# A change to a kernel

A Trainium2 kernel in raw Bass. Each change is traced through the code before it is run; then its result is given, and at the end why.

## The inputs

From the reference program:

~~~python
kernel_name = 'mk_perceiver_d1_seqx_r4_5a2f39'
~~~

The reference program's inputs, by name, type and shape:

~~~text
x: float32 [2, 256, 512]
ctx_2048: float32 [2, 4096, 512]
itok_BxS_0_1023: int32 [2, 256]
L0_xattn_W_kvc: float32 [512, 128]
L0_xattn_W_dq: float32 [512, 192]
L0_xattn_W_uq: float32 [192, 2048]
L0_xattn_W_qr: float32 [192, 1024]
L0_xattn_W_uk: float32 [128, 2048]
L0_xattn_W_kr: float32 [128, 64]
L0_xattn_W_uv: float32 [128, 2048]
L0_xattn_W_o: float32 [2048, 512]
L0_attn_Wq: float32 [512, 1024]
L0_attn_Wk: float32 [512, 512]
L0_attn_Wv: float32 [512, 512]
L0_attn_Wo: float32 [1024, 512]
L0_ffn_w_gate: float32 [1408, 512]
L0_ffn_w_up: float32 [1408, 512]
L0_ffn_w_down: float32 [512, 1408]
L0_ffn_up_reorder_index: int32 [512]
L0_ffn_down_reorder_index: int32 [1408]
~~~

## The kernel

This version passes the check below. Parts that the changes do not touch are left out, as marked.

~~~python
from contextlib import ExitStack
import numpy as np
import concourse.bass as bass
from concourse import mybir
F32 = mybir.dt.float32
BF16 = mybir.dt.bfloat16
I32 = mybir.dt.int32
U32 = mybir.dt.uint32
ALU = mybir.AluOpType
ACT = mybir.ActivationFunctionType
AX = mybir.AxisListType
P = 128
B, S, D = 2, 256, 512
# ... lines 14 to 16 left out
DC = D // P
H, HD, KVC, QC, R = 16, 128, 128, 192, 64
QLO, QHI = P, QC - P
LOOKBACK = 8
WIN = LOOKBACK + 1
GQ = P // H
NG = P // GQ
GK = WIN * GQ
GN = 96
XSCALE = 1.0 / float(np.sqrt(np.float32(HD + R)))
NEG = -1e30
NH, NKV, AD = 16, 8, 64
# ... lines 29 to 31 left out
VW = 66
FI = 1408
NB = FI // P
FCH = [(0, 3), (3, 3), (6, 3), (9, 2)]
NCH = len(FCH)
FW = 3 * P
NPC = NB + D // P
THALF = [(0, 6), (6, 5)]
ROUND = 1.5 * 2.0 ** 14
# ... lines 41 to 47 stand in the diff
class Banks:
    def __init__(self, tensors, done, read):
        self.tensors, self.done, self.read = tensors, done, read
        self.n, self.n_done, self.n_read = 0, [0] * len(tensors), [0] * len(tensors)
        self.slots = {}
    def take(self, key):
        assert key not in self.slots, key
        i = self.n % len(self.tensors)
        self.n += 1
        free = (self.read[i], self.n_read[i])
        self.n_done[i] += 1
        self.n_read[i] += 1
        s = Slot(self.tensors[i], free, (self.done[i], self.n_done[i]), (self.read[i], self.n_read[i]))
        self.slots[key] = s
        return s
class Own:
    def __init__(self, sem):
        self.sem, self.n = sem, 0
    def inc(self, ins):
        self.n += 1
        ins.then_inc(self.sem, 1)
def on_act(kind, i):
    return i % 2 == 0
def units(i):
# ... lines 72 to 77 stand in the diff
    def __init__(self, nc, at):
        self.nc, self.at = nc, at
    def put(self, name, shape, dt=F32):
        size = int(np.prod(shape[1:])) * (2 if dt == BF16 else 4)
        t = self.nc.alloc_sbuf_tensor_at(name, shape, dt, offset=self.at)
        self.at += (size + 31) // 32 * 32
        return t
def build(nc, a, out):
    with ExitStack() as es:
        T, A, V, G, SP = nc.tensor, nc.scalar, nc.vector, nc.gpsimd, nc.sync
        def sem(name):
            return es.enter_context(nc.semaphore(name))
        banks = Banks([es.enter_context(nc.psum_tensor(f"ps{i}", [P, 512], F32)) for i in range(7)],
                      [sem(f"s_ps_done{i}") for i in range(7)], [sem(f"s_ps_read{i}") for i in range(7)])
        obank = Banks([es.enter_context(nc.psum_tensor("psO", [P, 512], F32))], [sem("s_po_done")], [sem("s_po_read")])
        at, ot_at = banks.slots, obank.slots
        m = Arena(nc, (nc.sbuf_base + 31) // 32 * 32)
        ident, identb = m.put("ident", [P, P]), m.put("identb", [P, P], BF16)
        x1, tab = m.put("x1", [P, NT * D]), m.put("tab", [P, NT * P])
        half, st = m.put("half", [P, 1]), m.put("st", [P, 12])
        hN, hT = m.put("hN", [P, D]), m.put("hT", [P, D])
        segi = m.put("segi", [P, NT], I32)
# ... lines 100 to 111 stand in the diff
        vo = m.put("vo", [P, H * D])
        wqr_lo, wqr_hi = m.put("wqr_lo", [P, H * R]), m.put("wqr_hi", [P, H * R])
        wdq, wkvc, wkr = m.put("wdq", [P, DC * QC]), m.put("wkvc", [P, DC * KVC]), m.put("wkr", [P, 2 * R])
        pat, mtmp = m.put("pat", [P, 2 * GK]), m.put("mtmp", [P, 2 * GK])
        msk, eg = m.put("msk", [P, GN], BF16), m.put("eg", [P, NG * P], BF16)
        at_tiles = m.at
        kn = m.put("kn", [P, NG * KVC])
        pt = [m.put(f"pt{i}", [P, 4 * P]) for i in range(2)]
        pr = [m.put(f"pr{i}", [P, 4 * GK]) for i in range(4)]
# ... lines 121 to 125 left out
        kc, kr = m.put("kc", [P, NG * GK + GN - GK]), m.put("kr", [P, NG * GK + GN - GK])
        rtT = m.put("rtT", [P, WIN * P])
        qa, qr, qn = (m.put(n, [P, P * H]) for n in ("qa", "qr", "qn"))
# ... lines 129 to 131 left out
        wset = [dict(uq_lo=m.put(f"uq_lo{s}", [P, HG * HD]), uq_hi=m.put(f"uq_hi{s}", [QHI, HG * HD]),
                     uk=m.put(f"uk{s}", [KVC, HG * HD]), uv=m.put(f"uv{s}", [KVC, HG * HD]),
                     wo=m.put(f"wo{s}", [HD, HG * D])) for s in range(2)]
# ... lines 135 to 138 left out
        xf, xm, xq, xqT = m.put("xf", [P, D]), m.put("xm", [P, D], BF16), m.put("xq", [P, D], BF16), m.put("xqT", [P, D], BF16)
        ot = m.put("ot", [P, D])
        assert m.at <= at_fold
        m = Arena(nc, at_fold)
        wao = m.put("wao", [P, 8 * D])
        assert m.at <= at_vo
        m = Arena(nc, at_vo)
        qwg, qwu = m.put("qwg", [P, DC * FI], BF16), m.put("qwu", [P, DC * FI], BF16)
        qwd = m.put("qwd", [P, NB * D], BF16)
        wsg, wsu, wsd = m.put("wsg", [P, FI]), m.put("wsu", [P, FI]), m.put("wsd", [P, D])
        tm = m.put("tm", [P, FI], BF16)
# ... lines 150 to 154 left out
        tqT = m.put("tqT", [P, FI], BF16)
# ... lines 156 to 159 left out
        qT, kT = [m.put(f"qT{i}", [P, NKV * P]) for i in range(2)], [m.put(f"kT{i}", [P, NKV * P]) for i in range(3)]
        v1 = [m.put(f"v{i}", [P, NKV * VW]) for i in range(NT)]
        g, t = [m.put(f"g{i}", [P, FW]) for i in range(2)], m.put("t", [P, FI])
        tq = m.put("tq", [P, FI], BF16)
# ... lines 164 to 167 left out
        qrows = nc.dram_tensor("q_rows", (FI, 2 * D), BF16).ap()
        qdown = nc.dram_tensor("q_down", (D, FI), BF16).ap()
        scales = nc.dram_tensor("q_scales", (2 * NB + D // P, P), F32).ap()
        ld = {n: sem("s_ld_" + n) for n in (
# ... lines 172 to 178 stand in the diff
        s_var_s, s_rstd_s, s_hN_s = sem("s_var_s"), sem("s_rstd_s"), sem("s_hN_s")
        s_var_f, s_rstd_f, s_xf = sem("s_var_f"), sem("s_rstd_f"), sem("s_xf")
        s_idx, s_eg, s_zero, s_msk, s_qn = sem("s_idx"), sem("s_eg"), sem("s_zero"), sem("s_msk"), sem("s_qn")
# ... lines 182 to 188 stand in the diff
        def take(key, ring=banks):
            ps = ring.take(key)
            if ps.free[1]:
                T.wait_ge(*ps.free)
            return ps
        def by_hq(buf, h0, n):
            return buf[:].rearrange("p (q h) -> p h q", h=H)[:, h0:h0 + n, :]
        def matmuls(parts):
            for o, terms in parts:
                for n, (l, rh) in enumerate(terms):
                    ins = T.matmul(o, l, rh, start=n == 0, stop=n == len(terms) - 1)
            return ins
        def pe_head_transposes(h):
            s, e, r = h // HG % 2, h % HG * HD, h // HG // 2 + 1
            ps = take(("tr", h))
            for k, o, n in (("uq_lo", 0, P), ("uq_hi", P, QHI), ("uk", QC, P), ("uv", QC + P, P)):
                if h % HG == 0:
                    T.wait_ge(ld_w[s][k], 16 * r)
                ins = T.transpose(ps.t[:, o:o + n], wset[s][k][:, e:e + HD], ident[0:n, 0:n])
            ins.then_inc(ps.done[0], 1)
        def pe_head_fold(h):
            s, e, r = h // HG % 2, h % HG * D, h // HG // 2 + 1
            t = tw[h % 2]
            pg = take(("g", h))
# ... lines 213 to 215 left out
            pv = take(("vo", h))
            if h % HG == 0:
                T.wait_ge(ld_w[s]["wo"], 16 * r)
            matmuls([(pv.t[:], [(t[:, QC + P:QC + 2 * P], wset[s]["wo"][:, e:e + D])])]).then_inc(pv.done[0], 1)
        def pe_h_transpose(key, made, no):
            ps = take(key)
            T.wait_ge(made, no + 1)
            for k in range(DC):
                ins = T.transpose(ps.t[:, k * P:(k + 1) * P], hN[:, k * P:(k + 1) * P], ident[:])
            ins.then_inc(ps.done[0], 1)
        def pe_window_transposes(ti, s):
            for jj in range(3):
                ps = take(("wt", ti, 3 * s + jj))
                for k in range(DC):
                    o = (3 * s + jj) * D + k * P
                    ins = T.transpose(ps.t[:, k * P:(k + 1) * P], cg[:, o:o + P], ident[:])
                ins.then_inc(ps.done[0], 1)
        def pe_key_latents(ti, s):
            ps = take(("kl", ti, s))
# ... lines 235 to 239 left out
        def pe_output_projection(ti):
            po = take(("xo", ti), obank)
# ... lines 242 to 244 left out
            matmuls([(po.t[:], [(ov[:, h, :], vo[:, h * D:(h + 1) * D]) for h in range(H)])]).then_inc(po.done[0], 1)
        def pe_cross(ti):
# ... lines 247 to 257 left out
            for s in range(3):
                ps = take(("rt", ti, s))
                for jj in range(3):
                    ins = T.transpose(ps.t[:, jj * P:(jj + 1) * P], rt[:, (3 * s + jj) * P:(3 * s + jj + 1) * P], ident[:])
                ins.then_inc(ps.done[0], 1)
            pq = take(("qc", ti))
# ... lines 264 to 272 left out
            for n in range(2):
                ps = take(("qr", ti, n))
# ... lines 275 to 277 left out
            for n in range(4):
                ps = take(("qa", ti, n))
# ... lines 280 to 284 left out
            for s in range(3):
                ps = take(("kr", ti, s))
                T.wait_ge(*at["kl", ti, s].read)
                matmuls([(ps.t[:, 0:3 * P], [(wkr[:], kc[:, s * 3 * P:(s + 1) * 3 * P])])]).then_inc(ps.done[0], 1)
            for n in range(4):
                ps = take(("qT", ti, n))
                T.wait_ge(s_qn, 2 * ti + n // 2 + 1)
                for i in range(4):
# ... lines 293 to 298 stand in the diff
                T.wait_ge(*at["kr", ti, s].read)
            T.wait_ge(s_msk, ti + 1)
            if ti == 0:
                T.wait_ge(s_eg, 1)
                T.wait_ge(s_zero, 1)
            for n in range(4):
                ps = take(("sc", ti, n))
                matmuls([(ps.t[:, i * GN:(i + 1) * GN],
                          [(eg[:, g * P:(g + 1) * P], msk[:]),
# ... lines 308 to 318 stand in the diff
                pe_output_projection(ti - 1)
            for n in range(4):
                T.wait_ge(*at["kn", ti, n].read)
            pe_weights_transposed(ti, 0)
            for n in range(4):
                if n < 3:
                    pe_weights_transposed(ti, n + 1)
                ps = take(("oc", ti, n))
                T.wait_ge(*at["pT", ti, n].read)
                q = pt[n % 2]
                matmuls([(ps.t[:, i * P:(i + 1) * P], [(kn[:, (4 * n + i) * P:(4 * n + i + 1) * P],
                                                        q[:, i * P:(i + 1) * P])]) for i in range(4)]).then_inc(ps.done[0], 1)
        def pe_weights_transposed(ti, n):
            ps = take(("pT", ti, n))
            T.wait_ge(s_prob, 4 * ti + n + 1)
            for i in range(4):
                ins = T.transpose(ps.t[0:GK, i * P:(i + 1) * P], pr[n][:, i * GK:(i + 1) * GK], ident[:])
            ins.then_inc(ps.done[0], 1)
        def pe_project_queries(i, n):
            ps = take(("sq", i, n))
# ... lines 339 to 344 left out
        def pe_project_keys(i):
            ps = take(("sk", i))
# ... lines 347 to 349 left out
        def pe_project_values(i):
            ps = take(("sv", i))
# ... lines 352 to 354 left out
        def pe_project_transposes(i):
            for n in range(2):
                ps = take(("sqT", i, n))
                T.wait_ge(s_sn, 3 * i + n + 1)
                for j in range(4):
                    ins = T.transpose(ps.t[:, j * P:(j + 1) * P], sn[:, (4 * n + j) * P:(4 * n + j + 1) * P], ident[:])
                ins.then_inc(ps.done[0], 1)
            T.wait_ge(s_sn, 3 * i + 3)
            for n in range(2):
                ps = take(("skT", i, n))
                for j in range(4):
                    ins = T.transpose(ps.t[:, j * P:(j + 1) * P], kn2[:, (4 * n + j) * P:(4 * n + j + 1) * P], ident[:])
                ins.then_inc(ps.done[0], 1)
# ... lines 368 to 371 left out
        def pe_scores(i, u):
# ... lines 373 to 376 left out
            ps = [take(("s", i, u, r)) for r in range(REP)]
            ends = [None, None]
            for n, (kh, kt) in enumerate(unit_blocks(i, u)):
                for r in range(REP):
                    h = slice(r * AD, (r + 1) * AD)
                    ends[r] = T.matmul(ps[r].t[:, n * P:(n + 1) * P], kT[kt % 3][h, kh * P:(kh + 1) * P],
                                       qT[i % 2][h, kh * P:(kh + 1) * P], start=True, stop=True, tile_position=(r * AD, 0))
            for r in range(REP):
                ends[r].then_inc(ps[r].done[0], 1)
        def pe_values(i, u):
# ... lines 387 to 393 left out
            for pair in range(khs[0] // 2, khs[-1] // 2 + 1):
                y = take(("y", i, pair))
# ... lines 396 to 399 left out
        def pe_attention_out(i):
            for n in range(2):
                ps = take(("yT", i, n))
                T.wait_ge(*at["y", i, 3].read)
                for j in range(4):
                    ins = T.transpose(ps.t[:, j * P:(j + 1) * P], yn[:, (4 * n + j) * P:(4 * n + j + 1) * P], ident[:])
                ins.then_inc(ps.done[0], 1)
            ps = take(("so", i))
# ... lines 408 to 411 left out
            matmuls([(ps.t[:], [(yT[:, k * P:(k + 1) * P], wao[:, k * D:(k + 1) * D]) for k in range(8)])]).then_inc(ps.done[0], 1)
        def pe_ffn_in(i):
            ps = take(("xq", i))
            T.wait_ge(s_xq, i + 1)
            pb = ps.t[:].bitcast(BF16)
            for k in range(DC):
                ins = T.transpose(pb[:, k * P:(k + 1) * P], xq[:, k * P:(k + 1) * P], identb[:])
            ins.then_inc(ps.done[0], 1)
            for c in range(NCH):
                o, n = chunk(c)
                for key, qw in (("pg", qwg), ("pu", qwu)):
                    ps = take((key, i, c))
                    T.wait_ge(*at["xq", i].read)
                    if i == 0 and c == 0:
                        T.wait_ge(ld["qwg" if key == "pg" else "qwu"], 16 * DC)
                    matmuls([(ps.t[:, 0:n], [(xqT[:, k * P:(k + 1) * P], qw[:, k * FI + o:k * FI + o + n])
                                             for k in range(DC)])]).then_inc(ps.done[0], 1)
        def pe_ffn_out(i):
            for n, (o, blocks) in enumerate(THALF):
                ps = take(("tq", i, n))
                T.wait_ge(s_tq, 2 * i + n + 1)
                pb = ps.t[:].bitcast(BF16)
                for j in range(blocks):
                    ins = T.transpose(pb[:, j * P:(j + 1) * P], tq[:, (o + j) * P:(o + j + 1) * P], identb[:])
                ins.then_inc(ps.done[0], 1)
            po = take(("pd", i), obank)
            if i == 0:
                T.wait_ge(ld["qwd"], 16 * NB)
            for n in range(2):
                T.wait_ge(*at["tq", i, n].read)
            matmuls([(po.t[:], [(tqT[:, k * P:(k + 1) * P], qwd[:, k * D:(k + 1) * D]) for k in range(NB)])]).then_inc(po.done[0], 1)
        def tensor_program():
            T.wait_ge(ld["ident"], 16)
# ... lines 445 to 513 left out
        def copy_out(dst, ps, src):
            A.wait_ge(*ps.done)
            A.activation(dst, src, ACT.Copy).then_inc(ps.read[0], 1)
        def act_cross(ti):
            for m in range(9):
                if on_act("wt", m):
                    cb = ct[(3 * ti + m // 3) % 2]
                    if 3 * ti + m // 3 >= 2:
                        c0 = 3 * ti + m // 3 - 2
                        A.wait_ge(*at["kl", c0 // 3, c0 % 3].done)
# ... lines 524 to 529 stand in the diff
                    ps = at["rt", ti, s]
                    if ti:
                        A.wait_ge(*at["kr", ti - 1, s].read)
                    copy_out(rtT[:].rearrange("p (g j q) -> p j g q", g=NG, j=WIN)[:, 3 * s:3 * s + 3], ps,
                             ps.t[:, 0:3 * P].rearrange("p (j g q) -> p j g q", j=3, g=NG))
            pq = at["qc", ti]
# ... lines 536 to 576 stand in the diff
        def act_project_values(i):
            ps = at["sv", i]
            copy_out(v1[i][:].rearrange("p (h w) -> p h w", w=VW)[:, :, 0:AD], ps, ps.t[:].rearrange("p (h d) -> p h d", h=NKV))
        def act_project_transposes(i):
            if i >= 2:
                A.wait_ge(*at["s", i - 2, units(i - 2) - 1, 1].done)
            copy_out(qT[i % 2][:, 0:512], at["sqT", i, 0], at["sqT", i, 0].t[:])
            if i >= 3:
                A.wait_ge(*at["s", i - 2, units(i - 2) - 1, 1].done)
            copy_out(kT[i % 3][:, 0:512], at["skT", i, 0], at["skT", i, 0].t[:])
        def act_unit(i, u):
# ... lines 588 to 594 left out
            for r in range(REP):
                ps = at["s", i, u, r]
                A.wait_ge(*ps.done)
                A.activation(x[:, r * 512:(r + 1) * 512], ps.t[:], ACT.Tanh, scale=ASCALE / SOFTCAP).then_inc(ps.read[0], 1)
            for r in range(REP):
                A.wait_ge(*at["s", i, u, r].read)
            A.activation(x[:], x[:], ACT.Exp, scale=SOFTCAP).then_inc(s_px, 1)
        def act_attention_out(i):
            if i:
                A.wait_ge(*at["so", i - 1].done)
            copy_out(yT[:, 0:512], at["yT", i, 0], at["yT", i, 0].t[:])
        def act_x_magnitude(i):
            A.wait_ge(s_xtop, i + 1)
            act.inc(A.activation(xf[:], xf[:], ACT.Copy, scale=xs[:, 2:3]))
# ... lines 609 to 611 left out
            A.activation(xm[:], xf[:], ACT.Abs, scale=2.0 ** 20).then_inc(s_xmag, 1)
        def act_x_transposed(i):
            if i:
                A.wait_ge(*at["pu", i - 1, NCH - 1].done)
            copy_out(xqT[:], at["xq", i], at["xq", i].t[:].bitcast(BF16)[:, 0:D])
# ... lines 617 to 621 left out
        def act_t_magnitude(i):
# ... lines 623 to 625 left out
            for o, blocks in THALF:
                e = slice(o * P, (o + blocks) * P)
                act.inc(A.activation(t[:, e], t[:, e], ACT.Copy, scale=ts[:, 1:2]))
                A.wait_ge(act.sem, act.n)
                A.activation(tm[:, e], t[:, e], ACT.Abs, scale=2.0 ** 20).then_inc(s_tmag, 1)
        def act_t_transposed(i):
            if i:
                A.wait_ge(*ot_at["pd", i - 1].done)
            for n, (o, blocks) in enumerate(THALF):
                ps = at["tq", i, n]
                copy_out(tqT[:, o * P:(o + blocks) * P], ps, ps.t[:].bitcast(BF16)[:, 0:blocks * P])
        def scalar_program():
            for h in range(H):
# ... lines 639 to 641 left out
                copy_out(tw[h % 2][:], ps, ps.t[:, 0:2 * P + QC])
# ... lines 643 to 645 left out
            A.wait_ge(*at["kn", NT - 1, 3].done)
# ... lines 647 to 693 left out
        def copy_in(dst, ps, src):
            V.wait_ge(*ps.done)
            V.tensor_copy(dst, src).then_inc(ps.read[0], 1)
        def dve_layer_norm(xin, st, hN, var, rstd, made, no):
            dve.inc(V.bn_stats(st[:, 0:6], xin))
            V.wait_ge(dve.sem, dve.n)
            dve.inc(V.bn_aggr(st[:, 6:8], st[:, 0:6]))
            V.wait_ge(dve.sem, dve.n)
            V.tensor_scalar(st[:, 8:9], st[:, 7:8], EPS, None, ALU.add).then_inc(var, 1)
            V.wait_ge(rstd, no + 1)
            V.tensor_scalar(hN[:], xin, st[:, 6:7], st[:, 9:10], ALU.subtract, ALU.mult).then_inc(made, 1)
# ... lines 705 to 715 left out
        def dve_output_projection(ti):
            xin, po = x1[:, ti * D:(ti + 1) * D], ot_at["xo", ti]
            V.wait_ge(*po.done)
            V.tensor_tensor(xin, po.t[:], xin, ALU.add).then_inc(po.read[0], 1)
        def dve_indices():
            V.wait_ge(ld["segi"], 16)
            V.wait_ge(ld["bstart"], 16)
            dve.inc(V.tensor_copy(seg[:], segi[:]))
            V.wait_ge(dve.sem, dve.n)
            dve.inc(V.tensor_scalar(beg[:], seg[:], -float(LOOKBACK), 0.0, ALU.add, ALU.max))
            V.wait_ge(dve.sem, dve.n)
            dve.inc(V.tensor_scalar(beg[:], beg[:], float(LK - WIN), None, ALU.min))
            V.wait_ge(dve.sem, dve.n)
            V.tensor_tensor(idxc[:], beg[:], bstart[:], ALU.add).then_inc(s_idx, 1)
            V.tensor_copy(idxr[:], beg[:]).then_inc(s_idx, 1)
            dve.inc(V.tensor_tensor(upos[:], seg[:], beg[:], ALU.subtract))
            V.wait_ge(ld["ident"], 16)
            V.tensor_copy(eg[:].rearrange("p (q h) -> p q h", h=H), ident[:].unsqueeze(2).to_broadcast([P, P, H])).then_inc(s_eg, 1)
        def dve_cross(ti):
            for s in range(4):
                if s == 1:
                    xin = x1[:, ti * D:(ti + 1) * D]
# ... lines 738 to 742 left out
                if s < 3:
                    for m in range(3 * s, 3 * s + 3):
                        if not on_act("wt", m):
# ... lines 746 to 749 left out
                            copy_in(ct[(3 * ti + s) % 2][:].rearrange("p (k j q) -> p k j q", k=DC, j=3)[:, :, m % 3, :], ps,
                                    ps.t[:].rearrange("p (k q) -> p k q", k=DC))
                if s:
                    ps = at["kl", ti, s - 1]
                    if ti:
# ... lines 755 to 761 stand in the diff
                V.wait_ge(*at["sc", ti - 1, 3].done)
            uc = upos[:, ti:ti + 1]
            V.tensor_scalar(mtmp[:, 0:GK], pat[:, GK:], uc, NEG, ALU.is_gt, ALU.mult)
            dve.inc(V.tensor_scalar(mtmp[:, GK:], pat[:, GK:], uc, -float(LOOKBACK), ALU.subtract, ALU.is_lt))
            V.wait_ge(dve.sem, dve.n)
            dve.inc(V.scalar_tensor_tensor(mtmp[:, GK:], mtmp[:, GK:], NEG, mtmp[:, 0:GK], ALU.mult, ALU.add))
            V.wait_ge(dve.sem, dve.n)
            if ti == 0:
                V.wait_ge(s_zero, 1)
            V.tensor_tensor(msk[:, 0:GK], mtmp[:, GK:], pat[:, 0:GK], ALU.add).then_inc(s_msk, 1)
            for s in range(3):
                if not on_act("rt", s):
                    ps = at["rt", ti, s]
                    copy_in(rtT[:].rearrange("p (g j q) -> p j g q", g=NG, j=WIN)[:, 3 * s:3 * s + 3], ps,
# ... lines 776 to 778 left out
            for n in range(2):
                if 2 * ti + n:
                    V.wait_ge(s_qn, 2 * ti + n)
                dve_rope(at["qr", ti, n], 8, tab[:, ti * P:ti * P + AD], tab[:, ti * P + AD:ti * P + 2 * AD], ra, rb, s_rot)
            for n in range(4):
# ... lines 784 to 790 stand in the diff
                V.wait_ge(*ps.done)
                rv = rtT[:, s * 3 * P:(s + 1) * 3 * P]
                V.tensor_tensor(kr[:, s * 3 * P:(s + 1) * 3 * P], ps.t[:, 0:3 * P], rv, ALU.mult).then_inc(ps.read[0], 1)
            for n in range(4):
# ... lines 795 to 800 stand in the diff
                pv = p[:].rearrange("p (g k) -> p g k", g=4)
                if ti:
                    V.wait_ge(*at["pT", ti - 1, n].done)
                V.wait_ge(*ps.done)
# ... lines 805 to 820 stand in the diff
                if ti:
                    V.wait_ge(*ot_at["xo", ti - 1].done)
                ps = at["oc", ti, n]
# ... lines 824 to 858 stand in the diff
            else:
                V.wait_ge(*at["hT", NT - 1].done)
            dve_layer_norm(x1[:, i * D:(i + 1) * D], st_s, hN, s_var_s, s_rstd_s, s_hN_s, i)
# ... lines 862 to 867 left out
        def dve_project_transposes(i):
            if i >= 2:
                V.wait_ge(*at["s", i - 2, units(i - 2) - 1, 1].done)
            copy_in(qT[i % 2][:, 512:1024], at["sqT", i, 1], at["sqT", i, 1].t[:])
            copy_in(kT[i % 3][:, 512:1024], at["skT", i, 1], at["skT", i, 1].t[:])
        def dve_values(i, pair):
# ... lines 874 to 878 left out
            dve.inc(V.reciprocal(rd[:], y.t[:, AD:AD + (2 * REP - 1) * VW + 1:VW]))
# ... lines 880 to 882 left out
        def dve_attention_out(i):
            if i:
                V.wait_ge(*at["so", i - 1].done)
            copy_in(yT[:, 512:1024], at["yT", i, 1], at["yT", i, 1].t[:])
        def dve_attention_add(i):
            ps, xo = at["so", i], x1[:, i * D:(i + 1) * D]
            V.wait_ge(*ps.done)
            V.tensor_tensor(xo, ps.t[:], xo, ALU.add).then_inc(ps.read[0], 1)
        def dve_x_norm(i):
# ... lines 892 to 894 left out
            dve_layer_norm(x1[:, i * D:(i + 1) * D], st_f, xf, s_var_f, s_rstd_f, s_xf, i)
# ... lines 896 to 899 left out
            dve.inc(V.tensor_reduce(xs[:, 0:1], xf[:], AX.X, ALU.max, apply_absolute_value=True))
            V.wait_ge(dve.sem, dve.n)
            dve.inc(V.reciprocal(xs[:, 1:2], xs[:, 0:1]))
            dve.inc(V.tensor_scalar(xs[:, 3:4], xs[:, 0:1], -1.0 / FP8_MAX, None, ALU.mult))
            V.wait_ge(dve.sem, dve.n - 1)
            V.tensor_scalar(xs[:, 2:3], xs[:, 1:2], FP8_MAX, None, ALU.mult).then_inc(s_xtop, 1)
        def dve_x_round(i):
            V.wait_ge(s_xmag, i + 1)
            dve.inc(V.scalar_tensor_tensor(xf[:], xm[:], ROUND, xf[:], ALU.max, ALU.add))
# ... lines 909 to 911 left out
            V.scalar_tensor_tensor(xq[:], xm[:], ROUND, xf[:], ALU.max, ALU.subtract).then_inc(s_xq, 1)
        def dve_gate_scale(i, c):
            o, n = chunk(c)
            ps = at["pg", i, c]
            if i == 0 and c == 0:
                V.wait_ge(ld["wsg"], 16)
                V.wait_ge(*at["kn", NT - 1, 3].done)
# ... lines 919 to 930 left out
        def dve_gate(i, c):
# ... lines 932 to 934 left out
            dve.inc(V.tensor_tensor(t[:, o:o + n], t[:, o:o + n], g[c % 2][:, 0:n], ALU.mult))
            V.wait_ge(dve.sem, dve.n)
            dve.inc(V.tensor_reduce(tops[:, c:c + 1], t[:, o:o + n], AX.X, ALU.max, apply_absolute_value=True))
# ... lines 938 to 944 left out
        def dve_t_top(i):
# ... lines 946 to 949 left out
            dve.inc(V.tensor_reduce(ts[:, 0:1], tops[:], AX.X, ALU.max))
            V.wait_ge(dve.sem, dve.n)
            dve.inc(V.reciprocal(ts[:, 3:4], ts[:, 0:1]))
            dve.inc(V.tensor_scalar(ts[:, 2:3], ts[:, 0:1], -1.0 / FP8_MAX, None, ALU.mult))
            V.wait_ge(dve.sem, dve.n - 1)
            V.tensor_scalar(ts[:, 1:2], ts[:, 3:4], FP8_MAX, None, ALU.mult).then_inc(s_ttop, 1)
        def dve_t_round(i):
            if i:
                V.wait_ge(*at["tq", i - 1, 1].done)
            for n, (o, blocks) in enumerate(THALF):
                e = slice(o * P, (o + blocks) * P)
                V.wait_ge(s_tmag, 2 * i + n + 1)
                dve.inc(V.scalar_tensor_tensor(t[:, e], tm[:, e], ROUND, t[:, e], ALU.max, ALU.add))
                V.wait_ge(dve.sem, dve.n)
                V.scalar_tensor_tensor(tq[:, e], tm[:, e], ROUND, t[:, e], ALU.max, ALU.subtract).then_inc(s_tq, 1)
        def dve_finish(i):
            po, xin = ot_at["pd", i], x1[:, i * D:(i + 1) * D]
# ... lines 967 to 973 left out
            V.tensor_tensor(ot[:], ot[:], xin, ALU.add).then_inc(s_ot, 1)
        def vector_program():
            dve_indices()
            V.wait_ge(ld["ident"], 16)
            V.tensor_copy(identb[:], ident[:]).then_inc(s_identb, 1)
            V.wait_ge(s_zero, 1)
            for h in range(H):
# ... lines 981 to 985 left out
                copy_in(vo[:, h * D:(h + 1) * D], ps, ps.t[:])
# ... lines 987 to 1058 left out
        def pool_rstd(st, var, rstd, no):
            G.wait_ge(var, no + 1)
            G.tensor_tensor(st[:, 9:10], st[:, 8:9], half[:], ALU.pow).then_inc(rstd, 1)
        def pool_gather(ti):
            if ti == 0:
                G.wait_ge(s_idx, 2)
            else:
                G.wait_ge(*at["wt", ti - 1, 8].done)
            G.indirect_dma_start(cg[:], None, a["ctx"].rearrange("b s d -> (b s) d"),
                                 bass.IndirectOffsetOnAxis(ap=idxc[:, ti:ti + 1], axis=0)).then_inc(ld["cg"], 16)
            if ti:
                G.wait_ge(*at["rt", ti - 1, 2].done)
            G.indirect_dma_start(rt[:], None, a["ktab"],
                                 bass.IndirectOffsetOnAxis(ap=idxr[:, ti:ti + 1], axis=0)).then_inc(ld["rt"], 16)
        def pool_rope(ps, dst, ra_, rb_, first, rot, made):
            av = ra_[:].rearrange("p (h d) -> p h d", h=8)
            bv = rb_[:].rearrange("p (h d) -> p h d", h=8)
            G.wait_ge(rot, 2 * first)
            G.wait_ge(*ps.read)
            G.tensor_tensor(dst.rearrange("p (h c d) -> p h c d", h=8, c=2), av.unsqueeze(2).to_broadcast([P, 8, 2, AD]),
                            bv.unsqueeze(2).to_broadcast([P, 8, 2, AD]), ALU.add).then_inc(made, 1)
        def pool_cross(ti):
# ... lines 1081 to 1110 stand in the diff
            bv = sbb[j % 2][:].rearrange("p (h d) -> p h d", h=8)
            ps = at["sk", i] if n == 2 else at["sq", i, n]
            G.wait_ge(s_srot, 2 * j + 2)
            G.wait_ge(*ps.read)
            if n == 2:
                if i:
                    G.wait_ge(*at["skT", i - 1, 1].done)
                G.tensor_tensor(kn2[:].rearrange("p (h c d) -> p h c d", h=8, c=2), av.unsqueeze(2).to_broadcast([P, 8, 2, AD]),
                                bv.unsqueeze(2).to_broadcast([P, 8, 2, AD]), ALU.add).then_inc(s_sn, 1)
            else:
                if i:
                    G.wait_ge(*at["sqT", i - 1, n].done)
                G.tensor_tensor(sn[:, n * 512:(n + 1) * 512], sa[j % 2][:], sbb[j % 2][:], ALU.add).then_inc(s_sn, 1)
        def pool_mask(i, u):
            no = unit_no(i, u)
            G.wait_ge(s_px, no + 1)
            if no == 0:
                G.wait_ge(ld["tri"], 16)
            if i % TPB:
                x = px[no % 3][:].rearrange("p (h k q) -> p h k q", k=2, q=P)[:, :, 1, :]
                G.tensor_tensor(x, x, tri[:].unsqueeze(1).to_broadcast([P, 4, P]), ALU.mult).then_inc(s_tri, 1)
            else:
                x = px[no % 3][:].rearrange("p (h q) -> p h q", q=P)
                G.tensor_tensor(x, x, tri[:].unsqueeze(1).to_broadcast([P, 8, P]), ALU.mult).then_inc(s_tri, 1)
        def gpsimd_program():
            G.memset(half[:], -0.5)
            pool_gather(0)
            G.memset(g_hi[:], 0.0)
            G.memset(wqr_hi[:], 0.0)
            G.memset(msk[:], 0.0).then_inc(s_zero, 1)
            G.wait_ge(*at["vo", H - 1].read)
            G.memset(kn[:], 0.0)
            for t in pt:
                G.memset(t[:], 0.0)
            for t in (kc, kr):
                ins = G.memset(t[:, NG * GK:], 0.0)
# ... lines 1147 to 1152 stand in the diff
            G.wait_ge(*at["kn", NT - 1, 3].done)
            for v in v1:
                ins = G.memset(v[:].rearrange("p (x w) -> p x w", w=VW)[:, :, AD:], 1.0)
            ins.then_inc(s_v1, 1)
# ... lines 1157 to 1181 left out
            pool_mask(3, 0)
            pool_mask(3, 1)
            pool_mask(3, 2)
            pool_rstd(st_f, s_var_f, s_rstd_f, 2)
# ... lines 1186 to 1202 stand in the diff
            SP.dma_start(bstart[:], a["bstart"]).then_inc(ld["bstart"], 16)
            SP.dma_start(di[:], a["d_idx"].rearrange("(c p) -> p c", p=P)).then_inc(ld["di"], 16)
            for g in range(H // HG):
# ... lines 1206 to 1222 left out
            SP.wait_ge(s_zero, 1)
# ... lines 1224 to 1228 left out
            SP.wait_ge(*at["rt", NT - 1, 2].done)
            SP.dma_start(wv[:].rearrange("p (k n) -> p k n", k=DC), a["Wv"].rearrange("(k p) n -> p k n", p=P)).then_inc(ld["wv"], 16)
            sp_piece(12)
            SP.wait_ge(*at["qa", NT - 1, 3].done)
            SP.dma_start(wao[:].rearrange("p (k n) -> p k n", k=8), a["Wo"].rearrange("(k p) n -> p k n", p=P)).then_inc(ld["wao"], 16)
            sp_piece(13)
            sp_piece(14)
            SP.wait_ge(put_wb, 16 * NPC)
            SP.dma_start(wq[:].rearrange("p (k n) -> p k n", k=DC), a["Wq"].rearrange("(k p) n -> p k n", p=P)).then_inc(ld["wq"], 16)
            SP.wait_ge(s_wsc, NPC)
            SP.dma_start(scales.rearrange("c p -> p c"), wsc[:]).then_inc(put_sc, 16)
            SP.wait_ge(*ot_at["xo", NT - 1].done)
            SP.dma_start(tri[:], a["tri"]).then_inc(ld["tri"], 16)
            for k in range(DC):
                SP.dma_start_transpose(qwg[:, k * FI:(k + 1) * FI], qrows[:, k * P:(k + 1) * P]).then_inc(ld["qwg"], 16)
            for k in range(DC):
                SP.dma_start_transpose(qwu[:, k * FI:(k + 1) * FI], qrows[:, D + k * P:D + (k + 1) * P]).then_inc(ld["qwu"], 16)
            for k in range(NB):
                SP.dma_start_transpose(qwd[:, k * D:(k + 1) * D], qdown[:, k * P:(k + 1) * P]).then_inc(ld["qwd"], 16)
            SP.wait_ge(put_sc, 16)
            sv = scales[0:2 * NB, :].rearrange("(c g) p -> g c p", g=2)
            SP.dma_start(wsg[:].rearrange("p (c q) -> p c q", c=NB), sv[0:1].to_broadcast([P, NB, P])).then_inc(ld["wsg"], 16)
            SP.dma_start(wsu[:].rearrange("p (c q) -> p c q", c=NB), sv[1:2].to_broadcast([P, NB, P])).then_inc(ld["wsu"], 16)
            SP.dma_start(wsd[:], scales[2 * NB:, :].rearrange("c p -> (c p)").unsqueeze(0).to_broadcast([P, D])).then_inc(ld["wsd"], 16)
# ... lines 1253 to 1262 left out
def constants():
# ... lines 1264 to 1268 left out
    ktab = np.concatenate([cos, cos, -sin, sin], axis=1).astype(f)
    q = np.arange(P)
    own = np.where((np.arange(GK)[None, :] % GQ) == (q[:, None] % GQ), 0.0, NEG)
    place = np.broadcast_to(np.arange(GK) // GQ, (P, GK))
    tiles = np.arange(NT)
    return {
# ... lines 1275 to 1277 left out
        "qtab": np.concatenate([ktab[:S]] * B, axis=0),
        "pat": np.concatenate([own, place], axis=1).astype(f),
        "bstart": np.broadcast_to((tiles // TPB * LK).astype(f), (P, NT)).copy(),
    }
NAMES = {
# ... lines 1283 to 1286 left out
    "w_down": "L0_ffn_w_down",
    "d_idx": "L0_ffn_down_reorder_index",
}
def kernel(**inputs):
# ... lines 1291 to 1293 left out
    arrays["in_w_gu"] = np.concatenate([inputs["L0_ffn_w_gate"], inputs["L0_ffn_w_up"]], axis=1)
# ... lines 1295 to 1298 left out
    out = nc.dram_tensor("out_0", (B, S, D), F32, kind="ExternalOutput").ap()
# ... lines 1300 to 1302 left out
~~~

## The check

Each version is built for the chip and then run in the instruction-level simulator with its race detector on. The run must end, and the outputs must be finite and agree with the reference within bounds. A version can fail by a data race, a semaphore race, a deadlock, NaN or inf, wrong values, a read of memory that it has not written, or a refusal by the build. The simulator fills memory that was never written with NaN and refuses most reads of bytes that still belong to an earlier tile.

## Change 1, to the kernel above

~~~diff
--- before.py
+++ after.py
@@ -41,7 +41,7 @@
 FP8_MAX = 448.0
 EPS = 1e-5
 HG = 4
-QUANT = [[(0, 1), (1, 1), (2, 1)], [(3, 1), (4, 1), (5, 2)], [(7, 1), (8, 1), (9, 2)], [(11, 1), (12, 1), (13, 3)]]
+QSTEPS = [[1, 1, 1, 1, 1, 1, 0, 0, 0, 0, 0]] + [[1, 1, 1, 0, 1, 1, 1, 1, 1, 0, 5]] * 2 + [[1, 1, 1, 0, 1, 1, 1, 1, 1, 0, 6]]
 class Slot:
     def __init__(self, t, free, done, read):
         self.t, self.free, self.done, self.read = t, free, done, read
@@ -72,6 +72,11 @@
     return 4 if i % TPB else 2
 def unit_no(i, u):
     return i // TPB * 6 + i % TPB * 2 + u
+def qsteps(ti, place):
+    first = sum(map(sum, QSTEPS[:ti])) + sum(QSTEPS[ti][:place])
+    return range(first, first + QSTEPS[ti][place])
+def qtops(ti, place):
+    return [(j + 2) // 3 for j in qsteps(ti, place) if (j == 0 or j % 3 == 1) and (j + 2) // 3 < NPC]
 def chunk(i):
     return FCH[i][0] * P, FCH[i][1] * P
 class Arena:
@@ -100,12 +105,12 @@
         seg, beg, upos, bstart = (m.put(n, [P, NT]) for n in ("seg", "beg", "upos", "bstart"))
         idxc, idxr, di = m.put("idxc", [P, NT], I32), m.put("idxr", [P, NT], I32), m.put("di", [P, NB], I32)
         wsc = m.put("wsc", [P, 2 * NB + D // P])
-        wst = [m.put(f"wst{i}", [P, 6]) for i in range(2)]
+        wst = [m.put(f"wst{i}", [P, 6]) for i in range(3)]
         at_rows = m.at
         cg, rt = m.put("cg", [P, WIN * D]), m.put("rt", [P, WIN * 2 * R])
         at_quant = m.at
-        wr = [m.put(f"wr{i}", [P, FI]) for i in range(2)]
-        wm, wb = m.put("wm", [P, FI], BF16), m.put("wb", [P, FI], BF16)
+        wr = [m.put(f"wr{i}", [P, FI]) for i in range(3)]
+        wm = [m.put(f"wm{i}", [P, FI], BF16) for i in range(2)]
         at_fold = m.at
         g_lo, g_hi = m.put("g_lo", [P, H * KVC]), m.put("g_hi", [P, H * KVC])
         at_vo = m.at
@@ -172,7 +177,7 @@
             "ident", "segi", "bstart", "pat", "wdq", "x1", "tab", "wkvc", "wkr", "wqr", "wq", "wk", "wv", "wao", "tri", "cg", "rt", "di",
             "qwg", "qwu", "qwd", "wsg", "wsu", "wsd")}
         ld_w = [{n: sem(f"s_ld_{n}{s}") for n in ("uq_lo", "uq_hi", "uk", "uv", "wo")} for s in range(2)]
-        ld_wr, ld_wd = [sem(f"s_ld_wr{i}") for i in range(2)], [sem(f"s_ld_wd{i}") for i in range(2)]
+        ld_wr, ld_wd = [sem(f"s_ld_wr{i}") for i in range(3)], [sem(f"s_ld_wd{i}") for i in range(3)]
         put_wb, put_sc = sem("s_put_wb"), sem("s_put_sc")
         stored = sem("s_stored")
         s_var, s_rstd, s_hN = sem("s_var"), sem("s_rstd"), sem("s_hN")
@@ -182,7 +187,7 @@
         s_rot, s_exp, s_rec, s_prob, s_qcz = sem("s_rot"), sem("s_exp"), sem("s_rec"), sem("s_prob"), sem("s_qcz")
         s_identb, s_v1, s_srot, s_sn = sem("s_identb"), sem("s_v1"), sem("s_srot"), sem("s_sn")
         s_px, s_tri = sem("s_px"), sem("s_tri")
-        s_wtop, s_wmag, s_wout, s_wsc = sem("s_wtop"), sem("s_wmag"), sem("s_wout"), sem("s_wsc")
+        s_wtop, s_wmag, s_wadd, s_wout, s_wsc = (sem(n) for n in ("s_wtop", "s_wmag", "s_wadd", "s_wout", "s_wsc"))
         s_xtop, s_xmag, s_xq, s_silu = sem("s_xtop"), sem("s_xmag"), sem("s_xq"), sem("s_silu")
         s_ttop, s_tmag, s_tq, s_ot = sem("s_ttop"), sem("s_tmag"), sem("s_tq"), sem("s_ot")
         dve, act = Own(sem("s_dve_own")), Own(sem("s_act_own"))
@@ -293,6 +298,12 @@
                     ins = T.transpose(ps.t[:, i * P:(i + 1) * P], qn[:, (4 * n + i) * P:(4 * n + i + 1) * P], ident[:])
                 ins.then_inc(ps.done[0], 1)
             for n in range(4):
+                ps = take(("kn", ti, n))
+                for i in range(4):
+                    g = 4 * n + i
+                    ins = T.transpose(ps.t[0:GK, i * P:(i + 1) * P], kc[:, g * GK:(g + 1) * GK], ident[:])
+                ins.then_inc(ps.done[0], 1)
+            for n in range(4):
                 T.wait_ge(*at["qa", ti, n].read)
                 T.wait_ge(*at["qT", ti, n].read)
             for s in range(3):
@@ -308,11 +319,6 @@
                            (qa[:, g * P:(g + 1) * P], kc[:, g * GK:g * GK + GN]),
                            (qr[:, g * P:(g + 1) * P], kr[:, g * GK:g * GK + GN])])
                          for i, g in enumerate(range(4 * n, 4 * n + 4))]).then_inc(ps.done[0], 1)
-                ps = take(("kn", ti, n))
-                for i in range(4):
-                    g = 4 * n + i
-                    ins = T.transpose(ps.t[0:GK, i * P:(i + 1) * P], kc[:, g * GK:(g + 1) * GK], ident[:])
-                ins.then_inc(ps.done[0], 1)
             if ti == NT - 1:
                 pe_h_transpose(("shT", 0), s_hN_s, 0)
             if ti:
@@ -524,6 +530,8 @@
                     ps = at["wt", ti, m]
                     copy_out(cb[:].rearrange("p (k j q) -> p k j q", k=DC, j=3)[:, :, m % 3, :], ps,
                              ps.t[:].rearrange("p (k q) -> p k q", k=DC))
+                if m % 3 == 2 and m > 2:
+                    act_quant(qtops(ti, m // 3 - 1))
             copy_out(hT[:], at["hT", ti], at["hT", ti].t[:])
             for s in range(3):
                 if on_act("rt", s):
@@ -536,41 +544,45 @@
             A.wait_ge(*pq.done)
             A.activation(qc[:, 0:P], pq.t[:, 0:P], ACT.Copy)
             A.activation(qc[0:QHI, P:2 * P], pq.t[0:QHI, P:2 * P], ACT.Copy).then_inc(pq.read[0], 1)
-            act_quant(*QUANT[ti][0])
-            for key, dst in (("qa", qa), ("qT", qr)):
-                for n in range(4):
-                    if on_act(key, n):
-                        ps = at[key, ti, n]
-                        copy_out(by_hq(dst, 4 * n, 4), ps, ps.t[:].rearrange("p (h q) -> p h q", h=4))
-            act_quant(*QUANT[ti][1])
+            act_quant(qtops(ti, 2) + qtops(ti, 3))
+            for n in (0, 2):
+                ps = at["qa", ti, n]
+                copy_out(by_hq(qa, 4 * n, 4), ps, ps.t[:].rearrange("p (h q) -> p h q", h=4))
+            act_quant(qtops(ti, 4))
+            for n in (0, 2):
+                ps = at["qT", ti, n]
+                copy_out(by_hq(qr, 4 * n, 4), ps, ps.t[:].rearrange("p (h q) -> p h q", h=4))
+            if ti == 0:
+                A.wait_ge(s_zero, 1)
+            for n in (0, 2):
+                ps = at["kn", ti, n]
+                copy_out(kn[0:GK, n * 512:(n + 1) * 512], ps, ps.t[0:GK, :])
+            act_quant(qtops(ti, 5))
             for n in range(4):
                 A.wait_ge(*at["sc", ti, n].read)
                 A.activation(pr[n][:], pr[n][:], ACT.Exp, scale=XSCALE).then_inc(s_exp, 1)
-                if on_act("kn", n):
-                    ps = at["kn", ti, n]
-                    if ti == 0 and n == 0:
-                        A.wait_ge(s_zero, 1)
-                    copy_out(kn[0:GK, n * 512:(n + 1) * 512], ps, ps.t[0:GK, :])
+                if n:
+                    act_quant(qtops(ti, 5 + n))
             if ti == NT - 1:
                 A.wait_ge(*at["qc", NT - 1].done)
                 copy_out(hT[:], at["shT", 0], at["shT", 0].t[:])
-            act_quant(*QUANT[ti][2])
+            act_quant(qtops(ti, 9) + qtops(ti, 10))
             for n in range(4):
                 ps = at["pT", ti, n]
                 if n >= 2:
                     A.wait_ge(*at["oc", ti, n - 2].done)
                 copy_out(pt[n % 2][0:GK, :], ps, ps.t[0:GK, :])
-        def act_quant(first, count):
-            for p in range(first, min(first + count, NPC)):
+        def act_quant(pieces):
+            for p in pieces:
                 segs, e = (2, 2 * D) if p < NB else (1, FI)
-                w, s, n = wr[p % 2], wst[p % 2], e // segs
+                w, s, n = wr[p % 3], wst[p % 3], e // segs
                 A.wait_ge(s_wtop, p + 1)
-                if p:
-                    A.wait_ge(s_wout, p)
                 for k in range(segs):
                     act.inc(A.activation(w[:, k * n:(k + 1) * n], w[:, k * n:(k + 1) * n], ACT.Copy, scale=s[:, 4 + k:5 + k]))
+                if p >= 2:
+                    A.wait_ge(put_wb, 16 * (p - 1))
                 A.wait_ge(act.sem, act.n)
-                A.activation(wm[:, 0:e], w[:, 0:e], ACT.Abs, scale=2.0 ** 20).then_inc(s_wmag, 1)
+                A.activation(wm[p % 2][:, 0:e], w[:, 0:e], ACT.Abs, scale=2.0 ** 20).then_inc(s_wmag, 1)
         def act_h_transposed(i):
             A.wait_ge(*at["sv", i - 1].done)
             copy_out(hT[:], at["shT", i], at["shT", i].t[:])
@@ -755,7 +767,7 @@
                         V.wait_ge(*at["kn", ti - 1, 3].done)
                     copy_in(kc[:, 0:NG * GK].rearrange("p (g j q) -> p j g q", g=NG, j=WIN)[:, 3 * s - 3:3 * s], ps,
                             ps.t[:, 0:3 * P].rearrange("p (j g q) -> p j g q", j=3, g=NG))
-            dve_quant(*QUANT[ti][0])
+                dve_quant(ti, s)
             if ti == 0:
                 V.wait_ge(ld["pat"], 16)
             else:
@@ -784,7 +796,7 @@
                 if not on_act("qa", n):
                     ps = at["qa", ti, n]
                     copy_in(by_hq(qa, 4 * n, 4), ps, ps.t[:].rearrange("p (h q) -> p h q", h=4))
-            dve_quant(*QUANT[ti][1])
+                    dve_quant(ti, 4 + n // 2)
             for s in range(3):
                 ps = at["kr", ti, s]
                 V.wait_ge(*at["rt", ti, s].read)
@@ -795,6 +807,9 @@
                 if not on_act("qT", n):
                     ps = at["qT", ti, n]
                     copy_in(by_hq(qr, 4 * n, 4), ps, ps.t[:].rearrange("p (h q) -> p h q", h=4))
+            for n in (1, 3):
+                ps = at["kn", ti, n]
+                copy_in(kn[0:GK, n * 512:(n + 1) * 512], ps, ps.t[0:GK, :])
             for n in range(4):
                 p, s, ps = pr[n], sm[n], at["sc", ti, n]
                 sv = ps.t[:, 0:4 * GN].rearrange("p (g k) -> p g k", g=4)[:, :, 0:GK]
@@ -805,16 +820,14 @@
                 dve.inc(V.tensor_reduce(s[:, 0:4], sv, AX.X, ALU.max))
                 V.wait_ge(dve.sem, dve.n)
                 V.tensor_tensor(pv, sv, s[:, 0:4].unsqueeze(2).to_broadcast([P, 4, GK]), ALU.subtract).then_inc(ps.read[0], 1)
+                dve_quant(ti, 6 + n)
                 V.wait_ge(s_exp, 4 * ti + n + 1)
                 dve.inc(V.tensor_reduce(s[:, 4:8], pv, AX.X, ALU.add))
                 V.wait_ge(dve.sem, dve.n)
                 V.reciprocal(s[:, 8:12], s[:, 4:8]).then_inc(s_rec, 1)
-                if not on_act("kn", n):
-                    ps = at["kn", ti, n]
-                    copy_in(kn[0:GK, n * 512:(n + 1) * 512], ps, ps.t[0:GK, :])
             if ti == NT - 1:
                 dve_self_norm(0)
-            dve_quant(*QUANT[ti][2])
+            dve_quant(ti, 10)
             if ti:
                 dve_output_projection(ti - 1)
             for n in range(4):
@@ -824,35 +837,40 @@
                 copy_in(oc[:, n * 512:(n + 1) * 512], ps, ps.t[:])
         def dve_piece_top(p):
             o, segs = (2 * p, 2) if p < NB else (p + NB, 1)
-            w, s = wr[p % 2], wst[p % 2]
+            w, s = wr[p % 3], wst[p % 3]
             if p < NB:
-                V.wait_ge(ld_wr[p % 2], 16 * (p // 2 + 1))
+                V.wait_ge(ld_wr[p % 3], 16 * (p // 3 + 1))
             else:
-                V.wait_ge(ld_wd[p % 2], 16 * ((p - NB) // 2 + 1))
+                V.wait_ge(ld_wd[p % 3], 16 * ((p - NB) // 3 + 1))
             sv = (w[:, 0:2 * D] if segs == 2 else w[:]).rearrange("p (s n) -> p s n", s=segs)
-            if p >= 2:
-                V.wait_ge(s_wmag, p - 1)
+            if p >= 3:
+                V.wait_ge(s_wmag, p - 2)
             dve.inc(V.tensor_reduce(s[:, 0:segs], sv, AX.X, ALU.max, apply_absolute_value=True))
             V.wait_ge(dve.sem, dve.n)
             dve.inc(V.reciprocal(s[:, 2:2 + segs], s[:, 0:segs]))
             V.tensor_scalar(wsc[:, o:o + segs], s[:, 0:segs], -1.0 / FP8_MAX, None, ALU.mult).then_inc(s_wsc, 1)
             V.wait_ge(dve.sem, dve.n)
             V.tensor_scalar(s[:, 4:4 + segs], s[:, 2:2 + segs], FP8_MAX, None, ALU.mult).then_inc(s_wtop, 1)
+        def dve_piece_round(p):
+            e = 2 * D if p < NB else FI
+            w, x = wr[p % 3][:, 0:e], wm[p % 2][:, 0:e]
+            V.wait_ge(s_wmag, p + 1)
+            V.scalar_tensor_tensor(w, x, 1.5 * 2.0 ** 14, w, ALU.max, ALU.add).then_inc(s_wadd, 1)
         def dve_piece_out(p):
             e = 2 * D if p < NB else FI
-            w = wr[p % 2]
-            V.wait_ge(s_wmag, p + 1)
-            dve.inc(V.scalar_tensor_tensor(w[:, 0:e], wm[:, 0:e], 1.5 * 2.0 ** 14, w[:, 0:e], ALU.max, ALU.add))
-            V.wait_ge(dve.sem, dve.n)
-            if p:
-                V.wait_ge(put_wb, 16 * p)
-            V.scalar_tensor_tensor(wb[:, 0:e], wm[:, 0:e], 1.5 * 2.0 ** 14, w[:, 0:e], ALU.max, ALU.subtract).then_inc(s_wout, 1)
-        def dve_quant(first, count):
-            for k in range(first, first + count):
-                if k:
-                    dve_piece_out(k - 1)
-                if k < NPC:
-                    dve_piece_top(k)
+            w, x = wr[p % 3][:, 0:e], wm[p % 2][:, 0:e]
+            V.wait_ge(s_wadd, p + 1)
+            V.scalar_tensor_tensor(x, x, 1.5 * 2.0 ** 14, w, ALU.max, ALU.subtract).then_inc(s_wout, 1)
+        def dve_quant(ti, place):
+            for j in qsteps(ti, place):
+                if j == 0:
+                    dve_piece_top(0)
+                elif j % 3 == 1 and (j + 2) // 3 < NPC:
+                    dve_piece_top((j + 2) // 3)
+                elif j % 3 == 2:
+                    dve_piece_round((j - 1) // 3)
+                elif j % 3 == 0:
+                    dve_piece_out((j - 1) // 3)
         def dve_self_norm(i):
             if i:
                 V.wait_ge(*at["shT", i - 1].done)
@@ -1081,30 +1099,31 @@
             pool_rstd(st, s_var, s_rstd, ti)
             if ti + 1 < NT:
                 pool_gather(ti + 1)
-            pool_quant(*QUANT[ti][0])
+            for place in range(4):
+                pool_quant(ti, place)
             for n in range(2):
                 if ti:
                     G.wait_ge(*at["qT", ti - 1, 3].done)
                 pool_rope(at["qr", ti, n], qn[:, n * 1024:(n + 1) * 1024], ra, rb, 2 * ti + n + 1, s_rot, s_qn)
-            pool_quant(*QUANT[ti][1])
+            pool_quant(ti, 4)
+            pool_quant(ti, 5)
             for n in range(4):
                 pv = pr[n][:].rearrange("p (g k) -> p g k", g=4)
                 G.wait_ge(s_rec, 4 * ti + n + 1)
                 G.tensor_tensor(pv, pv, sm[n][:, 8:12].unsqueeze(2).to_broadcast([P, 4, GK]), ALU.mult).then_inc(s_prob, 1)
-            pool_quant(*QUANT[ti][2])
+            for place in range(6, 11):
+                pool_quant(ti, place)
         def pool_rows(p):
-            if p >= NB:
-                return
-            if p >= 2:
-                G.wait_ge(s_wout, p - 1)
+            if p >= 3:
+                G.wait_ge(s_wout, p - 2)
             else:
                 G.wait_ge(ld["di"], 16)
-            G.indirect_dma_start(wr[p % 2][:, 0:2 * D], None, a["w_gu"],
-                                 bass.IndirectOffsetOnAxis(ap=di[:, p:p + 1], axis=0)).then_inc(ld_wr[p % 2], 16)
-        def pool_quant(first, count):
-            for k in range(first, first + count):
-                if k:
-                    pool_rows(k + 1)
+            G.indirect_dma_start(wr[p % 3][:, 0:2 * D], None, a["w_gu"],
+                                 bass.IndirectOffsetOnAxis(ap=di[:, p:p + 1], axis=0)).then_inc(ld_wr[p % 3], 16)
+        def pool_quant(ti, place):
+            for j in qsteps(ti, place):
+                if j and j % 3 == 0 and j // 3 + 2 < NB:
+                    pool_rows(j // 3 + 2)
         def pool_self_rope(i, n):
             j = 3 * i + n
             av = sa[j % 2][:].rearrange("p (h d) -> p h d", h=8)
@@ -1147,6 +1166,7 @@
             ins.then_inc(s_zero, 1)
             pool_rows(0)
             pool_rows(1)
+            pool_rows(2)
             for ti in range(NT):
                 pool_cross(ti)
             pool_rstd(st_s, s_var_s, s_rstd_s, 0)
@@ -1186,17 +1206,17 @@
             pool_mask(3, 3)
             pool_rstd(st_f, s_var_f, s_rstd_f, 3)
         def sp_down(p):
-            SP.wait_ge(s_wout, p - 1)
+            SP.wait_ge(s_wout, p - 2)
             r = (p - NB) * P
-            SP.dma_start(wr[p % 2][:], a["w_down"][r:r + P, :]).then_inc(ld_wd[p % 2], 16)
+            SP.dma_start(wr[p % 3][:], a["w_down"][r:r + P, :]).then_inc(ld_wd[p % 3], 16)
         def sp_piece(p):
             SP.wait_ge(s_wout, p + 1)
             if p < NB:
-                SP.dma_start(qrows[p * P:(p + 1) * P, :], wb[:, 0:2 * D]).then_inc(put_wb, 16)
+                SP.dma_start(qrows[p * P:(p + 1) * P, :], wm[p % 2][:, 0:2 * D]).then_inc(put_wb, 16)
             else:
-                SP.dma_start(qdown[(p - NB) * P:(p - NB + 1) * P, :], wb[:]).then_inc(put_wb, 16)
-            if NB <= p + 2 < NPC:
-                sp_down(p + 2)
+                SP.dma_start(qdown[(p - NB) * P:(p - NB + 1) * P, :], wm[p % 2][:]).then_inc(put_wb, 16)
+            if NB <= p + 3 < NPC:
+                sp_down(p + 3)
         def sync_program():
             SP.dma_start(ident[:], a["eye"]).then_inc(ld["ident"], 16)
             SP.dma_start(segi[:], a["itok"].rearrange("b (t p) -> p (b t)", p=P)).then_inc(ld["segi"], 16)
~~~

### Trace

1. The hunks, in order:
 - `QUANT` becomes `QSTEPS`, four rows of eleven places.
 - New helpers `qsteps` and `qtops`.
 - `wst` and `wr` go from two to three slots. `wm` goes from one to two, and `wb` goes away.
 - `ld_wr` and `ld_wd` go to three semaphores. `s_wadd` is new. `put_wb` stays one semaphore.
 - PE `kn` transposes move ahead of the scores.
 - ACT: quant calls are spread out, `kn` copies move ahead of `Exp`, and `act_quant` now waits on `put_wb`.
 - DVE: `kn` copies move ahead of the scores, and a piece is split into top, round and out.
 - Pool and SP: rows load three slots ahead, and stores read `wm[p % 2]`.

2. Step counts. Rows sum to 6, 13, 13 and 14, so 46 steps, j = 0..45. NB = 1408/128 = 11 and NPC = 11 + 4 = 15. Tops come at j = 0, 1, 4, ..., 40 (piece 14); j = 43 gives 15 and is skipped. Rounds come at j = 2, 5, ..., 44 and outs at j = 3, 6, ..., 45. Every piece gets one of each.

3. Load counts. `pool_rows(j // 3 + 2)` runs for j = 3..24, pieces 3..10; pieces 0..2 are preloaded. Slot 0 takes pieces 0, 3, 6, 9 with waits of 16, 32, 48, 64. Down pieces 11, 12, 13, 14 use slots 2, 0, 1, 2, and `(p - NB) // 3 + 1` gives 1, 1, 1, 2. Each load waits `s_wout` at p-2, so piece p-3 has left the slot, and one slot never has two loads in flight. These counts hold.

4. Is `wst` or `wr` reused too early? `V.wait_ge(s_wmag, p - 2)` for p >= 3 means ACT finished pieces 0..p-3, the last readers of that `wst` slot. `wr` is covered by the load's `s_wout` wait. Closed.

5. Same-engine hazards on DVE. Round writes `w` and increments `s_wadd`; out waits `s_wadd, p + 1` before reading `w`. Out works on `x` in place at identical positions. The operands are one bf16 and one fp32 SBUF tensor, as in the old instruction. Closed by the `s_wadd` wait.

6. Moved `kn`. Its transposes read only `kc[:, g*GK:(g+1)*GK]`. The `kr` loop before them waits for each `at["kl", ti, s].read`, so all nine columns per group are written. With seven banks, kn0..2 reuse the banks of kr0..2, kn3 that of qT0, and sc3 that of kn0. ACT reads kn0 before any `Exp`, so sc3 is freed without a cycle.

7. Waits on `at["kn", ti - 1, 3].done` used to imply the scores were done too; now they do not. Can DVE overwrite `kc` under the scores? In the previous tile DVE itself ran `V.wait_ge(*ps.done)` for all four `sc`. For ACT, `Exp` follows `sc.read`. Pool, before its `v1` memset, waited `s_rec` up to 16, which follows the scores. Those three close.

8. Quant deadlock? Top(k) is step 3k-2 and round(k) is step 3k+2, so four steps lie between. ACT piece k needs put k-2, hence out(k-2) at step 3k-3, which precedes its top. In tile 0, place 2 is round(0), and ACT does piece 0 after m = 5, which it reaches without that round. In tile 3, `dve_self_norm(0)` needs Pool to finish `pool_cross(3)`; no row loads remain there since j >= 32. No cycle in the printed lines. The SP lines holding the early `sp_piece` calls are left out.

9. Space. `wr` adds 5632 bytes and `wst` 32; the second `wm` replaces `wb`. The total cannot be formed, as several allocations are left out.

10. Now `put_wb`. Old `dve_piece_out(p)` ran `V.wait_ge(put_wb, 16 * p)` before writing `wb`, so out(p), and with it the store of p, came after all stores 0..p-1 had landed. At most one store was in flight. That wait is removed. The replacement is in ACT: `if p >= 2: A.wait_ge(put_wb, 16 * (p - 1))`, to know that store p-2 has left `wm[p % 2]`.

11. Can store p-1 be in flight at that wait? Take p = 6, tile 1, place 10, steps 14..18: round(4), out(4), top(6), round(5), out(5). ACT piece 6 starts after top(6) and waits `put_wb >= 80`, meant as stores 0..4. DVE goes on: round(5) needs `s_wmag >= 6`, which is ACT piece 5, already done; out(5) needs only `s_wadd >= 6`. Then `s_wout` = 6 and SP's `sp_piece(5)` wait is met. What held store 5 back is only ACT piece 5, which waited `put_wb >= 64`, stores 0..3. Nothing printed makes store 5 wait for store 4, or for ACT piece 6 to pass its wait.

12. So stores 4 and 5 may both be in flight on `put_wb`. The Trainium skill's DMA page says a DMA raises its semaphore in pieces from up to 16 engines, that completion is not FIFO per issuing engine, and that with two DMAs sharing a semaphore a wait can pass before the first has landed. Starting from 64, ten increments of store 4 and six of store 5 make 80. ACT then writes `wm[0]` while store 4 still reads it. Does SP's queue order close this? No, that page denies it.

13. Do other printed SP waits close it? `sp_piece` waits only `s_wout`. Between pieces 13 and 14 there is nothing; between 11 and 12 there is `rt` done, and between 12 and 13 `qa` done, neither being a store. Piece 14's wait, `put_wb >= 208`, meets store 13 likewise: out(13) at j = 42 needs ACT piece 13, not 14. The final `SP.wait_ge(put_wb, 16 * NPC)` is a full total and is safe. By timing, three DVE passes over about 1024 columns lie between outs 4 and 5, so store 4 would often have landed, but that is not an order.

14. Weighing. Counts, slots, bank order and moved `kn` hold. The fault is the intermediate wait on the shared `put_wb`, with up to two stores outstanding: increments of a later store can meet it. The resulting overwrite of `wm` would be a data race, but the ambiguous wait comes before it. The loads keep one semaphore per slot, while the stores, now double-buffered, do not. The forecast is a semaphore race; the remaining doubt is whether the detector treats stores on one queue as ordered.

Verdict before the run: it fails with a semaphore race (chance of passing: 27 in 100).

### Result

The version failed with a semaphore race.

~~~text
SemaphoreRace: SP (I-4781) increments semaphore 156:s_put_wb from 64 to 80 and is not ordered after Activation (I-2775)'s wait for it >= 64, which can be met by SP (I-4779) (incremented it to 64) and also by this update: on hardware the wait may pass after either.
~~~

## Trying a fix

Steps 11 and 12 found this, one piece later: I-2775 is ACT piece 5's wait for 64, I-4779 store 3, I-4781 store 4 (64 to 80), both on `s_put_wb`. The repair gives each `wm` slot its own store semaphore.

~~~diff
--- before.py
+++ after.py
@@ -179,5 +179,5 @@
         ld_w = [{n: sem(f"s_ld_{n}{s}") for n in ("uq_lo", "uq_hi", "uk", "uv", "wo")} for s in range(2)]
         ld_wr, ld_wd = [sem(f"s_ld_wr{i}") for i in range(3)], [sem(f"s_ld_wd{i}") for i in range(3)]
-        put_wb, put_sc = sem("s_put_wb"), sem("s_put_sc")
+        put_wb, put_sc = [sem(f"s_put_wb{i}") for i in range(2)], sem("s_put_sc")
         stored = sem("s_stored")
         s_var, s_rstd, s_hN = sem("s_var"), sem("s_rstd"), sem("s_hN")
@@ -581,5 +581,5 @@
                     act.inc(A.activation(w[:, k * n:(k + 1) * n], w[:, k * n:(k + 1) * n], ACT.Copy, scale=s[:, 4 + k:5 + k]))
                 if p >= 2:
-                    A.wait_ge(put_wb, 16 * (p - 1))
+                    A.wait_ge(put_wb[p % 2], 16 * (p // 2))
                 A.wait_ge(act.sem, act.n)
                 A.activation(wm[p % 2][:, 0:e], w[:, 0:e], ACT.Abs, scale=2.0 ** 20).then_inc(s_wmag, 1)
@@ -1213,7 +1213,7 @@
             SP.wait_ge(s_wout, p + 1)
             if p < NB:
-                SP.dma_start(qrows[p * P:(p + 1) * P, :], wm[p % 2][:, 0:2 * D]).then_inc(put_wb, 16)
+                SP.dma_start(qrows[p * P:(p + 1) * P, :], wm[p % 2][:, 0:2 * D]).then_inc(put_wb[p % 2], 16)
             else:
-                SP.dma_start(qdown[(p - NB) * P:(p - NB + 1) * P, :], wm[p % 2][:]).then_inc(put_wb, 16)
+                SP.dma_start(qdown[(p - NB) * P:(p - NB + 1) * P, :], wm[p % 2][:]).then_inc(put_wb[p % 2], 16)
             if NB <= p + 3 < NPC:
                 sp_down(p + 3)
@@ -1254,5 +1254,6 @@
             sp_piece(13)
             sp_piece(14)
-            SP.wait_ge(put_wb, 16 * NPC)
+            for i in range(2):
+                SP.wait_ge(put_wb[i], 16 * ((NPC + 1 - i) // 2))
             SP.dma_start(wq[:].rearrange("p (k n) -> p k n", k=DC), a["Wq"].rearrange("(k p) n -> p k n", p=P)).then_inc(ld["wq"], 16)
             SP.wait_ge(s_wsc, NPC)
~~~

Before piece p's wait, its slot has exactly p // 2 stores. The next one, store p, needs out(p), hence ACT piece p past that wait, so its increments are ordered after it. The final totals are 128 and 112, for eight and seven stores. One more semaphore is needed. The main risks are a left-out use of `put_wb` and a fault hidden behind the first, such as a weakened order around the moved `kn`. Chance of passing: 84 in 100.

The patched version passed the check.

The run confirms that the store counts per slot order each wait, and that no second fault shows up in the check; a chip run was not made. The patch cures the fault: store p follows ACT piece p's wait on the same semaphore. It adds one semaphore and gives up no overlap: stores of the two `wm` slots may still be in flight together. The calls of `sp_piece` for pieces 0 to 11 stand in left-out lines, so one store per piece is not read from the code there; the totals of 128 and 112 rest on it.

## Why change 1 failed

Where a wait counts DMA increments, as here, an increment that it did not count is safe only if it is ordered after the wait or after the increments that were counted. The Trainium skill's DMA page agrees: stores in flight on one semaphore can fill each other's count. The old kernel was protected by `V.wait_ge(put_wb, 16 * p)` before each out but the first.

A chip is exposed too: ACT could overwrite `wm[1]` while store 3 still reads it (not run).

The trace in hindsight. Steps 10 to 12 decided it, with the right cause; their example at piece 6 is unordered in the printed lines, but the message does not name it, and the SP lines around stores 4 and 5 are left out. Step 8 is false in "four steps lie between": from 3k-2 to 3k+2 three steps lie between. Its formula for the top also holds only from k = 1, since top(0) is step 0. Its deadlock result depends on neither. Step 3's `s_wout` wait holds for pieces 3 to 14; the loads of pieces 0 to 2 wait for `di`. Step 6's "nine columns per group" is false: they are nine window positions of eight columns each, 72 columns. Step 13 placed piece 11 before the `rt` wait, though that call is left out; steps 8 and 9 name their left-out lines. Its three wide DVE passes between outs 4 and 5 hold only if out(5) itself is counted: top(6)'s reduction and round(5) lie between. The result settles step 14's doubt: the detector does not take the increments of stores on one semaphore as ordered merely because the stores share a queue. The patched version's pass bears out step 8's finding of no cycle.

To carry over. When a change double-buffers the source of DMA stores and drops the wait that kept one store in flight, check whether each intermediate wait on a shared completion semaphore can be met by a later store that it does not count. If so, order that store after the wait or after the stores that the wait counts, or give each slot its own semaphore, on which the next store is so ordered.
